# A change to a kernel

A Trainium2 kernel in raw Bass. Each change is traced through the code before it is run; then its result is given, and at the end why.

## The inputs

From the reference program:

~~~python
kernel_name = 'mk_xattn_ffn_d1_seqx_r8_d4f3e3'
~~~

The reference program's inputs, by name, type and shape:

~~~text
x: float32 [8, 56, 256]
ctx_2048: float32 [8, 1500, 256]
mask_BxS2_ik0: int32 [8, 1500]
L0_xattn_Wq: float32 [256, 256]
L0_xattn_bq: float32 [256]
L0_xattn_Wk: float32 [256, 256]
L0_xattn_bk: float32 [256]
L0_xattn_Wv: float32 [256, 256]
L0_xattn_bv: float32 [256]
L0_xattn_Wo: float32 [256, 256]
L0_xattn_bo: float32 [256]
L0_xattn_ln_gamma: float32 [256]
L0_xattn_ln_beta: float32 [256]
L0_xattn_residual_scale: float32 []
L0_ffn_gate_w: float32 [256, 64]
L0_ffn_bias: float32 [64]
L0_ffn_w_gate: float32 [64, 256, 96]
L0_ffn_w_up: float32 [64, 256, 96]
L0_ffn_w_down: float32 [64, 96, 256]
L0_ffn_ws_gate: float32 [256, 96]
L0_ffn_ws_up: float32 [256, 96]
L0_ffn_ws_down: float32 [96, 256]
~~~

## The kernel

This version passes the check below. Parts that the changes do not touch are left out, as marked.

~~~python
from contextlib import ExitStack
import concourse.bass as bass
from concourse import mybir
F32 = mybir.dt.float32
I32 = mybir.dt.int32
BF16 = mybir.dt.bfloat16
F32R = mybir.dt.float32r
ALU = mybir.AluOpType
ACT = mybir.ActivationFunctionType
AX = mybir.AxisListType
B, S, H = 8, 56, 256
NH, HD = 16, 16
# ... lines 13 to 20 left out
NT = 4
TT = TOK // NT
KH = 2
HPH = NH // KH
E, TOPK, F = 64, 6, 96
NG, TOPG = 8, 4
EPG = E // NG
CAP = 2 * (256 * TOPK // E)
SLOT = 64
SCALE = 2.5
GE = 4
GROUPS = E // GE
QUAD = 4
SW = 32
EARLY = NT - 1
# ... lines 36 to 40 left out
def build(nc, x, ctx_in, mask_in, Wq, bq, Wk, bk, Wv, bv, Wo, bo, gamma, beta, rs, gate_w, rbias,
          w_gate, w_up, w_down, ws_gate, ws_up, ws_down, out):
    with ExitStack() as st:
        def sb(name, shape, dt=F32):
            return st.enter_context(nc.sbuf_tensor(name, shape, dt))
        def sem(name):
            return st.enter_context(nc.semaphore(name))
        PS = st.enter_context(nc.psum_tensor("PS", [128, 8, 512], F32))
# ... lines 49 to 51 left out
        before = sb("before", [TT, TT])
        ones = sb("ones", [TT, TT])
        slot_no = sb("slot_no", [TT, SLOT])
        x_sb = sb("x_sb", [TT, NT, H])
# ... lines 56 to 59 left out
        gamma_bc = sb("gamma_bc", [TT, H])
        beta_bc = sb("beta_bc", [TT, H])
        rbias_bc = sb("rbias_bc", [TT, E])
# ... lines 63 to 78 left out
        gate_sb = sb("gate_sb", [128, KH, E])
# ... lines 80 to 91 left out
        mv = sb("mv", [TT, NT, 2])
# ... lines 93 to 95 left out
        rstd = sb("rstd", [TT, NT])
        xn = sb("xn", [TT, NT, H])
# ... lines 98 to 112 left out
        den = sb("den", [TT, NT * NH])
# ... lines 114 to 118 left out
        delta = sb("delta", [TT, NT, H])
        x1 = sb("x1", [TT, NT, H])
        neg = sb("neg", [TT, NT, E])
        score = sb("score", [TT, NT, E])
        biased = sb("biased", [TT, NT, E])
# ... lines 124 to 129 left out
        cand = sb("cand", [TT, NT, E + 8])
        e_left = sb("e_left", [TT, NT, E + 8])
        pick = sb("pick", [TT, NT, E])
        wsum = sb("wsum", [TT, NT])
        wtok = sb("wtok", [TT, NT, E])
        fits = sb("fits", [TT, NT, E])
        slot = sb("slot", [TT, NT, E])
        used = [0, 0]
        xn_hi = place(TT, "p (i d) -> p i d", True, i=NT, d=H)
        xn_lo = place(TT, "p (i d) -> p i d", True, i=NT, d=H)
# ... lines 140 to 149 left out
        w3 = place(TT, "p (i x) -> p i x", i=NT, x=E * 3 // 2).bitcast(BF16).rearrange("p i (e w) -> p i e w", w=3)
# ... lines 151 to 154 left out
        x_first_in, x_in, b_in, mask_in_s, small_in = sem("x_first_in"), sem("x_in"), sem("b_in"), sem("mask_in"), sem("small_in")
        w_in = [sem(f"w_in{w}") for w in range(4)]
        ctx_loaded = [sem(f"ctx_loaded{j}") for j in range(PARTS)]
        ew_loaded = [sem(f"ew_loaded{j}") for j in range(QUAD)]
        out_done = sem("out_done")
        pool_step, dve_step = sem("pool_step"), sem("dve_step")
        ident_ready, pads_ready, consts = sem("ident_ready"), sem("pads_ready"), sem("consts")
        var_ready, rstd_ready = sem("var_ready"), sem("rstd_ready")
        wT_psum, wT_ready, w_lo_ready = sem("wT_psum"), sem("wT_ready"), sem("w_lo_ready")
        xh_ready, xT_psum, xT_ready = sem("xh_ready"), sem("xT_psum"), sem("xT_ready")
        q_psum, q_saved, qT_ready = sem("q_psum"), sem("q_saved"), sem("qT_ready")
        q_first_ready, qbd_ready, mask_ready = sem("q_first_ready"), sem("qbd_ready"), sem("mask_ready")
        cT_psum, cT_hi_ready, cT_ready = sem("cT_psum"), sem("cT_hi_ready"), sem("cT_ready")
        k_psum, kv_psum, k_raw, k_hi_ready, kT_ready, v_ready = (sem("k_psum"), sem("kv_psum"), sem("k_raw"), sem("k_hi_ready"),
                                                         sem("kT_ready"), sem("v_ready"))
        s_psum, exp_done, p_ready, pv_done, o_saved = (sem("s_psum"), sem("exp_done"), sem("p_ready"),
# ... lines 171 to 181 stand in the diff
        hT_psum, hT_ready = sem("hT_psum"), sem("hT_ready")
        z_psum, z_saved, eo_ready = sem("z_psum"), sem("z_saved"), sem("eo_ready")
        combined = sem("combined")
        y_ready = sem("y_ready")
        block = st.enter_context(nc.Block())
        turned_bank = PS[:, 0, 0:KH * 2 * TP].rearrange("p (k c t) -> p k c t", k=KH, c=2)
        key_bank = PS[:, 1, 0:KH * 2 * TPE].rearrange("p (j t) -> p j t", j=KH)
        value_bank = PS[0:TP, 2, :].rearrange("p (c d) -> p c d", c=2)
        spare = PS[:, 0:3:2, :]
        first_pair = PS[:, 6:8, :]
        def score_banks(n):
            return PS[0:TP, 3 + 2 * (n % 2):5 + 2 * (n % 2), 0:HPH * S]
        def y_bank(i):
            return PS[0:TT, i // 2, (i % 2) * H:(i % 2 + 1) * H]
        buf_banks = PS[:, 2:4, 0:2 * GE * CAP].rearrange("p k (g e s) -> p k g e s", g=2, e=GE)
        gu_bank = PS[:, 4, 0:4 * F].rearrange("p (c u f) -> p c u f", c=2, u=2)
        sw_bank = PS[:, 4, 4 * F:4 * F + 12].rearrange("p (c e w) -> p c e w", c=2, e=2)
        hT_bank = PS[0:F, 5, 0:GE * SLOT]
        def after(eng, s, value):
            if isinstance(value, int) and value <= 0:
                return
            eng.wait_ge(s, value)
# ... lines 204 to 210 left out
        def _(sp):
# ... lines 212 to 217 left out
            def load_weight(w, src):
                sp.dma_start(w_raw[:, w], src.rearrange("(o p) k -> p o k", p=128)).then_inc(w_in[w], 16)
            sp.dma_start(x_sb[:, 0:1], x_v[:, 0:1]).then_inc(x_first_in, 16)
# ... lines 221 to 224 left out
            sp.dma_start(x_sb[:, 1:NT], x_v[:, 1:NT]).then_inc(x_in, 16)
# ... lines 226 to 228 left out
            small = ((bo_bc, bo), (gamma_bc, gamma), (beta_bc, beta), (rbias_bc, rbias), (rs_bc, rs))
            for dst, src in small:
                sp.dma_start(dst[:], src.partition_broadcast(TT)).then_inc(small_in, 16)
            sp.dma_start(gate_sb[:], gate_w.rearrange("(k p) e -> p k e", p=128)).then_inc(small_in, 16)
            sp.dma_start(sg_sb[:], ws_gate.rearrange("(k p) e -> p k e", p=128)).then_inc(small_in, 16)
            sp.dma_start(su_sb[:], ws_up.rearrange("(k p) e -> p k e", p=128)).then_inc(small_in, 16)
            sp.dma_start(sd_sb[:], ws_down).then_inc(small_in, 16)
# ... lines 236 to 241 left out
            with sp.Fori(1, GROUPS // QUAD) as q:
# ... lines 243 to 250 left out
        def _(pool):
            done = [0]
            def step(ins):
                done[0] += 1
                ins.then_inc(pool_step, 1)
                pool.wait_ge(pool_step, done[0])
# ... lines 257 to 268 left out
            def inverse_roots(i0, i1, count):
                pool.wait_ge(var_ready, count)
                nc.gpsimd.tensor_tensor(rstd[:, i0:i1], var_eps[:, i0:i1], neg_half[:, i0:i1], ALU.pow).then_inc(rstd_ready, 1)
# ... lines 272 to 274 left out
            step(nc.gpsimd.memset(before[:], 1.0))
            step(nc.gpsimd.affine_select(out=before[:], in_=before[:], compare_op=ALU.is_ge, fill=0.0, base=-1,
                                         pattern=[[1, TT]], channel_multiplier=-1))
            def place_queries(b, halves=(0, 1)):
                for half in halves:
                    nc.gpsimd.tensor_tensor(
                        q_bd[:, b % 2, half],
                        (q_hi, q_lo)[half][:, :, bass.ds(b * S, S)].bitcast(F32).unsqueeze(2).to_broadcast([128, KH, HPH, S]),
                        head_mask[:].unsqueeze(1).unsqueeze(3).to_broadcast([128, KH, HPH, S]),
                        ALU.mult).then_inc(qbd_ready, 1)
            pool.wait_ge(qT_ready, 1)
            place_queries(0, (1,))
            place_queries(1)
            nc.gpsimd.memset(bufT[:], 0.0)
            nc.gpsimd.memset(ones[:], 1.0)
            nc.gpsimd.iota(slot_no[:], pattern=[[1, SLOT]], base=0, channel_multiplier=0,
# ... lines 291 to 309 stand in the diff
                after(pool, gu_psum, g - 1)
                p = put[:, c % 2].bitcast(F32).rearrange("p i e s -> p i (e s)")
                nc.gpsimd.tensor_tensor(put_b[:, c % 2], p, p, ALU.mult).then_inc(putb_ready, 1)
            for c in range(QUAD):
                narrow(c, c)
            with pool.Fori(1, GROUPS // QUAD) as q:
# ... lines 316 to 318 left out
        def _(act):
# ... lines 320 to 325 left out
            def weight_in(w, dst):
                act.wait_ge(wT_psum, w + 1)
                nc.scalar.copy(dst, PS[:, 3 + w % 3, :].rearrange("p (k o) -> p k o", k=KH)).then_inc(wT_ready, 1)
            def turned_rows(i0, i1, banks, psum, count, ready):
                act.wait_ge(psum, count)
                for k in range(KH):
                    nc.scalar.copy(xT[:, k, i0 * TT:i1 * TT], banks[:, k, 0:(i1 - i0) * TT]).then_inc(ready, 1)
            def exp_logits(i0, i1, count):
                act.wait_ge(logit_psum, count)
                nc.scalar.activation(neg[:, i0:i1], PS[0:TT, 0, i0 * E:i1 * E].rearrange("p (i e) -> p i e", i=i1 - i0),
                                     ACT.Exp, scale=-1.0).then_inc(neg_ready, 1)
            def context_hi(n, m):
                act.wait_ge(cT_psum, n + 1)
                after(act, kv_psum, n - 1)
                nc.scalar.copy(cT_hi[:, m % 2, :, :, 0:TP], turned_bank).then_inc(cT_hi_ready, 1)
            def keys_hi(n, m):
                act.wait_ge(k_raw, n + 1)
                after(act, s_psum, n * 2 - 2)
                nc.scalar.copy(kT_hi[:, m % 2], kT[:]).then_inc(k_hi_ready, 1)
            def exps(n, b, c):
                act.wait_ge(s_psum, n + 1)
                after(act, pv_done, n - 2)
# ... lines 348 to 361 left out
            def batch(b, last, beside=nothing, before_it=0):
                for m in range(PAIRS):
                    n = b * PAIRS + m
                    exps(n * 2, b, 2 * m)
                    beside(before_it + m)
# ... lines 367 to 378 left out
            weight_in(3, wT[:, 1])
            act.wait_ge(mask_ready, 1)
            batch(0, False, queries_beside, 0)
            batch(1, False, queries_beside, PAIRS)
            with act.Fori(2, B - 2) as b:
# ... lines 384 to 391 stand in the diff
            def group(g, c):
# ... lines 393 to 399 stand in the diff
                                   ).then_inc(z_saved, 1)
                act.wait_ge(hT_psum, g + 1)
                after(act, z_psum, (g - 1) * 3)
                nc.scalar.copy(hT[:, c % 2], hT_bank).then_inc(hT_ready, 1)
                act.wait_ge(z_psum, g * 3 + 3)
                nc.scalar.copy(eo_hi[:, c % 2], PS[:, 6 + (3 * c + 2) % 2, :].rearrange("p (k d) -> p k d", k=2)
# ... lines 406 to 408 left out
            with act.Fori(1, GROUPS // QUAD) as q:
# ... lines 410 to 412 left out
        def _(dve):
            done = [0]
            def step(ins):
                done[0] += 1
                ins.then_inc(dve_step, 1)
                dve.wait_ge(dve_step, done[0])
            def clean_bounds(dst, src, parts, cols):
                a, m = clean_a[0:parts, 0:cols], clean_m[0:parts, 0:cols]
                nc.vector.tensor_scalar(m, src, 0.0, 0.0, ALU.mult, ALU.is_equal)
                nc.vector.tensor_scalar(a, src, 0.0, LIMIT, ALU.max, ALU.min)
                step(nc.vector.tensor_scalar(dst, src, 0.0, -LIMIT, ALU.min, ALU.max))
            def clean_join(dst, src, parts, cols):
# ... lines 425 to 430 stand in the diff
                step(ins)
                for i in range(i0, i1):
                    ins = nc.vector.bn_aggr(mv[:, i], stats[:, i])
                step(ins)
                nc.vector.tensor_scalar(var_eps[:, i0:i1], mv[:, i0:i1, 1], EPS, None, ALU.add).then_inc(var_ready, 1)
            def normalise(i0, i1, dst, src, count):
                dve.wait_ge(rstd_ready, count)
                for i in range(i0, i1):
                    ins = nc.vector.tensor_scalar(dst[:, i], src[:, i], mv[:, i, 0:1], rstd[:, i:i + 1],
                                                  ALU.subtract, ALU.mult)
                step(ins)
# ... lines 442 to 444 left out
            nc.vector.memset(cand[:, :, E:], TOP_SENTINEL)
            dve.wait_ge(x_first_in, 16)
            moments(0, 1, x_sb)
            normalise(0, 1, xn, x_sb, 1)
            clean_bounds(xh[:, 0], xn[:, 0], TT, H)
            clean_join(xh[:, 0], xn[:, 0], TT, H)
            nc.vector.memset(den[:], 0.0).then_inc(xh_ready, 1)
            for w in range(2):
                dve.wait_ge(wT_ready, w + 2)
                nc.vector.tensor_tensor(wkv_lo[:, w], PS[:, 4 + w, :].rearrange("p (k o) -> p k o", k=KH),
                                        wkv_hi[:, w].bitcast(F32), ALU.subtract).then_inc(w_lo_ready, 1)
            dve.wait_ge(b_in, 48)
            def context_lo(n, m):
                dve.wait_ge(cT_hi_ready, n + 1)
                after(dve, kv_psum, n - 1)
                nc.vector.tensor_tensor(cT_lo[:, m % 2, :, :, 0:TP], turned_bank,
                                        cT_hi[:, m % 2, :, :, 0:TP].bitcast(F32), ALU.subtract).then_inc(cT_ready, 1)
            def keys(n, m):
                dve.wait_ge(k_psum, n + 1)
                after(dve, kT_ready, n)
                nc.vector.tensor_tensor(kT[:], key_bank, bqk[:, 1].unsqueeze(2).to_broadcast([128, KH, 2 * TPE]),
                                        ALU.add).then_inc(k_raw, 1)
            def keys_lo(n, m):
                dve.wait_ge(k_hi_ready, n + 1)
                after(dve, s_psum, n * 2 - 2)
                nc.vector.tensor_tensor(kT_lo[:, m % 2], kT[:], kT_hi[:, m % 2].bitcast(F32),
                                        ALU.subtract).then_inc(kT_ready, 1)
            def values(n, m):
                dve.wait_ge(kv_psum, n + 1)
                after(dve, pv_done, n * 2 - 2)
                nc.vector.tensor_tensor(
                    v_pair[:, m % 2, :, :, 0:HD], value_bank.rearrange("p c (h d) -> p (c h) d", d=HD).rearrange("p (c h) d -> p c h d", c=2),
                    bv_bc[0:TP].rearrange("p (h d) -> p h d", h=NH).unsqueeze(1).to_broadcast([TP, 2, NH, HD]),
                    ALU.add).then_inc(v_ready, 1)
# ... lines 479 to 494 stand in the diff
                step(nc.vector.tensor_scalar(g_off[:, tiles], g_pick[:, tiles], HUGE, -HUGE, ALU.mult, ALU.add))
            def first_best(i0, i1, values, left, width, count):
                for i in range(i0, i1):
                    ins = nc.vector.max(top8[:, i], values[:, i, 0:width])
                step(ins)
                step(nc.vector.memset(top8[:, i0:i1, count:8], TOP_SENTINEL))
# ... lines 501 to 503 left out
            def route_experts(i0, i1):
                n, tiles = i1 - i0, slice(i0, i1)
                cand_g = cand[:, tiles, 0:E].rearrange("p i (k e) -> p i k e", k=NG)
                step(nc.vector.tensor_tensor(cand_g, biased[:, tiles].rearrange("p i (k e) -> p i k e", k=NG),
                                             g_pick[:, tiles].unsqueeze(3).to_broadcast([TT, n, NG, EPG]), ALU.mult))
# ... lines 509 to 518 stand in the diff
                dve.wait_ge(pick_ready, count)
                step(nc.vector.tensor_tensor(wt, sc, pk, ALU.mult))
                step(nc.vector.tensor_reduce(ws, wt, AX.X, ALU.add))
                step(nc.vector.reciprocal(ws, ws))
                step(nc.vector.tensor_tensor(wt, wt, ws.unsqueeze(2).to_broadcast([TT, n, E]), ALU.mult))
                step(nc.vector.tensor_scalar(wt, wt, SCALE, None, ALU.mult))
                rest = wt
                for part in range(3):
                    step(nc.vector.tensor_copy(parts[:, :, :, part], rest))
                    if part < 2:
                        step(nc.vector.tensor_tensor(left, rest, parts[:, :, :, part], ALU.subtract))
# ... lines 530 to 536 stand in the diff
                step(nc.vector.tensor_tensor(fit, fit, pk, ALU.mult))
                step(nc.vector.tensor_tensor(sl, sl, fit, ALU.mult))
                step(nc.vector.tensor_scalar(sl, sl, -1.0, None, ALU.add))
            def clean_bounds2(dst, src, parts, k, cols):
                a, m = (t[0:parts, 0:k * cols].rearrange("p (k c) -> p k c", k=k) for t in (clean_a, clean_m))
                nc.vector.tensor_scalar(m, src, 0.0, 0.0, ALU.mult, ALU.is_equal)
                nc.vector.tensor_scalar(a, src, 0.0, LIMIT, ALU.max, ALU.min)
                step(nc.vector.tensor_scalar(dst, src, 0.0, -LIMIT, ALU.min, ALU.max))
            def clean_join2(dst, src, parts, k, cols):
                a, m = (t[0:parts, 0:k * cols].rearrange("p (k c) -> p k c", k=k) for t in (clean_a, clean_m))
                step(nc.vector.tensor_tensor(dst, dst, a, ALU.add))
                step(nc.vector.copy_predicated(dst, m, src))
            def queries_saved(i0, i1, banks, count):
                dve.wait_ge(q_psum, count)
                for j in range(KH):
                    ins = nc.vector.tensor_scalar(q_raw[:, j, 0:(i1 - i0) * TT], banks[:, j, 0:(i1 - i0) * TT],
                                                  bqk[:, 0, j:j + 1], None, ALU.add).then_inc(q_saved, 1)
                dve.wait_ge(q_saved, KH * count)
            def queries_split(i0, i1):
                cols = slice(i0 * TT, i1 * TT)
                step(nc.vector.tensor_copy(q_hi[:, :, cols], qT[:, :, 0:(i1 - i0) * TT]))
                nc.vector.tensor_tensor(q_lo[:, :, cols], qT[:, :, 0:(i1 - i0) * TT], q_hi[:, :, cols].bitcast(F32),
                                        ALU.subtract).then_inc(qT_ready, 1)
            def attention_output(i0, i1, heads):
                d, r, p = (t[:, i0 * NH:i1 * NH] for t in (den, rden, psum_p))
                step(nc.vector.tensor_copy(d, heads[:, :, HD]))
                step(nc.vector.reciprocal(r, d))
                step(nc.vector.tensor_tensor(p, d, r, ALU.mult))
                step(nc.vector.tensor_scalar(p, p, 1e-8, None, ALU.add))
                step(nc.vector.reciprocal(p, p))
                step(nc.vector.tensor_tensor(r, r, p, ALU.mult))
                nc.vector.tensor_tensor(ao[:, i0:i1].rearrange("p i (h d) -> p (i h) d", d=HD), heads[:, :, 0:HD],
                                        r.unsqueeze(2).to_broadcast([TT, (i1 - i0) * NH, HD]), ALU.mult).then_inc(ao_ready, 1)
            def delta_saved(i0, i1, count):
                dve.wait_ge(od_psum, count)
                for r in range(0, i1 - i0, 2):
                    w = min(2, i1 - i0 - r)
                    ins = nc.vector.tensor_tensor(
                        xn[:, i0 + r:i0 + r + w], spare[0:TT, r // 2, 0:w * H].rearrange("p (i d) -> p i d", i=w),
                        bo_bc[:].unsqueeze(1).to_broadcast([TT, w, H]), ALU.add).then_inc(od_saved, 1)
# ... lines 577 to 581 left out
            def queries_between(u):
                later = ((flat(xh[:, 1:NT]), flat(xn[:, 1:NT])) , (qT[:, :, 0:EARLY * TT], q_raw[:, :, 0:EARLY * TT]))
                if u == 0:
                    dve.wait_ge(x_in, 16)
                    moments(1, NT, x_sb)
                if u == 1:
                    normalise(1, NT, xn, x_sb, 2)
                    clean_bounds(*later[0], TT, EARLY * H)
                if u == 2:
                    clean_join(*later[0], TT, EARLY * H)
                    nc.vector.memset(den[:], 0.0).then_inc(xh_ready, 1)
# ... lines 593 to 597 left out
                    queries_split(1, NT)
            def rest_beside(u):
                if u in (0, 1):
                    dve.wait_ge(oT_psum, u + 1)
                    for r, i in enumerate(((0, 1), (2,))[u]):
                        nc.vector.tensor_copy(o_tok[:, i], spare[0:TT, r].rearrange("p (h x) -> p h x", x=SW)[:, :, 0:HD + 1]
# ... lines 604 to 609 stand in the diff
                    dve.wait_ge(oT_saved, EARLY)
                    attention_output(0, EARLY, o_tok.rearrange("p i h x -> p (i h) x"))
                if u == 2:
                    dve.wait_ge(small_in, 9 * 16)
                    step(nc.vector.tensor_scalar(rs_bc[:], rs_bc[:], 0.0, 0.3, ALU.max, ALU.min))
                if u == 4:
                    dve.wait_ge(od_saved, 2)
                    clean_bounds(d, n, TT, EARLY * H)
                    step(nc.vector.tensor_tensor(d, d, clean_a[0:TT, 0:EARLY * H], ALU.add))
                if u == 5:
                    step(nc.vector.copy_predicated(d, clean_m[0:TT, 0:EARLY * H], n))
# ... lines 621 to 638 stand in the diff
                    more = m + 1 < PAIRS or not last
                    clip(n * 2, 2 * m)
                    beside(before_it + m)
                    if more:
                        keys(n + 1, m + 1)
                        keys_lo(n + 1, m + 1)
                    clip(n * 2 + 1, 2 * m + 1)
                    if m + 2 < PAIRS or not last:
# ... lines 647 to 657 stand in the diff
            clean_join2(qT[:, :, 0:TT], q_raw[:, :, 0:TT], 128, KH, TT)
            queries_split(0, 1)
            dve.wait_ge(pads_ready, 1)
            nc.vector.tensor_tensor(q_bd[:, 0, 0], q_hi[:, :, 0:S].bitcast(F32).unsqueeze(2).to_broadcast([128, KH, HPH, S]),
                                    head_mask[:].unsqueeze(1).unsqueeze(3).to_broadcast([128, KH, HPH, S]),
                                    ALU.mult).then_inc(q_first_ready, 1)
# ... lines 664 to 669 left out
            step(nc.vector.tensor_scalar(sc_scale[:], attend[:], 1.0 / HD ** 0.5, None, ALU.mult))
            nc.vector.tensor_scalar(sc_bias[:], attend[:], 50.0, -50.0, ALU.mult, ALU.add).then_inc(mask_ready, 1)
            context_lo(1, 1)
            batch(0, False, queries_beside, queries_between, 0)
            batch(1, False, queries_beside, queries_between, PAIRS)
            with dve.Fori(2, B - 2) as b:
                batch(b, False)
            batch(B - 2, False, rest_beside, rest_between, 0)
            batch(B - 1, True, rest_beside, rest_between, PAIRS)
# ... lines 679 to 703 stand in the diff
                after(dve, buf_psum, q * (QUAD // 2) + c // 2)
                after(dve, putb_ready, g - 1)
                nc.vector.tensor_tensor(
                    put[:, c % 2], slot_no[:].unsqueeze(1).unsqueeze(1).to_broadcast([TT, NT, GE, SLOT]),
                    slot[:, :, bass.ds(g * GE, GE)].unsqueeze(3).to_broadcast([TT, NT, GE, SLOT]),
                    ALU.is_equal).then_inc(put_ready, 1)
            def gathered(q, c):
                g = q * QUAD + c
                dve.wait_ge(buf_psum, q * (QUAD // 2) + c // 2 + 1)
                after(dve, gu_psum, g - 1)
                nc.vector.tensor_copy(bufT[:, c % 2, :, :, 0:CAP], buf_banks[:, :, c % 2]).then_inc(buf_ready, 1)
            def hidden(g, c):
                dve.wait_ge(actg_ready, g + 1)
                for e in range(2):
                    r = slice(e * SLOT, (e + 1) * SLOT)
                    nc.vector.tensor_reduce(slot_w[r, c % 2], sw_bank[r, :, e, :], AX.X, ALU.add).then_inc(sw_ready, 1)
                dve.wait_ge(sw_ready, g * 2 + 2)
                after(dve, hT_psum, g - 1)
                for p in range(2):
                    nc.vector.scalar_tensor_tensor(out=h_sb[:, c % 2, p], in0=act_g[:, c % 2, p],
                                                   scalar=slot_w[:, c % 2, p:p + 1], in1=gu_bank[:, p, 1, :],
# ... lines 725 to 731 stand in the diff
                for c in range(QUAD):
                    g = q * QUAD + c
                    hidden(g, c)
                    if c % 2 == 1 and (c + 1 < QUAD or not last):
                        gathered(q, c + 1)
                        gathered(q, c + 2)
# ... lines 738 to 743 left out
            token_weights(EARLY, NT, 2)
            nc.vector.memset(den[:], 0.0).then_inc(w3_ready, 1)
            dve.wait_ge(shg_ready, 1)
            nc.vector.tensor_tensor(sh_h, sh_g, PS[0:F, 4, 0:TOK], ALU.mult).then_inc(shh_ready, 1)
            gathered(0, 0)
            gathered(0, 1)
            routes(0, 2)
            quad(0, False)
# ... lines 752 to 758 stand in the diff
        @block.tensor
        def _(pe):
            mm, turn = nc.tensor.matmul, nc.tensor.transpose
            def turn_weight(w):
                pe.wait_ge(w_in[w], 16)
                if w == 3:
                    pe.wait_ge(wT_ready, 1)
                for k in range(KH):
                    for o in range(KH):
                        ins = turn(PS[:, 3 + w % 3, k * H + o * 128:k * H + o * 128 + 128],
                                   w_raw[:, w, o, k * 128:k * 128 + 128], ident[:])
                ins.then_inc(wT_psum, 1)
            def turn_rows(i0, i1, src, banks, s):
                for k in range(KH):
                    for i in range(i0, i1):
                        ins = turn(banks[:, k, (i - i0) * TT:(i - i0 + 1) * TT], src[:, i, k * 128:(k + 1) * 128],
                                   ident[0:TT, 0:TT])
                ins.then_inc(s, 1)
            def queries(i0, i1, banks, count):
                pe.wait_ge(xT_ready, KH * count)
                for j in range(KH):
                    for k in range(KH):
                        ins = mm(banks[:, j, 0:(i1 - i0) * TT], wT[:, 0, k, j * 128:(j + 1) * 128],
                                 xT[:, k, i0 * TT:i1 * TT], start=(k == 0), stop=(k == KH - 1))
                ins.then_inc(q_psum, 1)
            def turn_output(tiles):
                for r, i in enumerate(tiles):
# ... lines 786 to 789 left out
            def project_output(i0, i1, count):
                pe.wait_ge(aoT_ready, KH * count)
                for i in range(i0, i1):
                    r = i - i0
                    for k in range(KH):
                        ins = mm(spare[0:TT, r // 2, (r % 2) * H:(r % 2 + 1) * H], xT[:, k, i * TT:(i + 1) * TT],
                                 wT[:, 1, k, :], start=(k == 0), stop=(k == KH - 1))
                ins.then_inc(od_psum, 1)
            def logits(i0, i1, count):
                pe.wait_ge(xT_ready, KH * count)
                for i in range(i0, i1):
                    for k in range(KH):
                        ins = mm(PS[0:TT, 0, i * E:(i + 1) * E], xT[:, k, i * TT:(i + 1) * TT], gate_sb[:, k, :],
                                 start=(k == 0), stop=(k == KH - 1))
                ins.then_inc(logit_psum, 1)
            def turned(n, m, b):
                after(pe, cT_ready, n)
# ... lines 807 to 814 left out
            def project_keys(n, m):
                pe.wait_ge(cT_ready, n + 1)
                after(pe, k_raw, n)
                hi, lo = (t[:, m % 2].rearrange("p k c t -> p k (c t)") for t in (cT_hi, cT_lo))
                for j in range(KH):
                    js = slice(j * 128, (j + 1) * 128)
                    terms = [(w[:, 0, k, js], c[:, k, :]) for k in range(KH)
                             for w, c in ((wkv_hi, hi), (wkv_hi, lo), (wkv_lo, hi))]
                    for t, (w, c) in enumerate(terms):
                        ins = mm(key_bank[:, j, :], w, c, start=(t == 0), stop=(t == len(terms) - 1))
                ins.then_inc(k_psum, 1)
            def project_values(n, m):
                after(pe, v_ready, n)
                for c in range(2):
# ... lines 829 to 831 left out
                    for t, (x, w) in enumerate(terms):
                        ins = mm(value_bank[:, c, :], x, w, start=(t == 0), stop=(t == len(terms) - 1))
                ins.then_inc(kv_psum, 1)
            def scores(n, c, b):
                after(pe, exp_done, n - 1)
                for j in range(KH):
                    q = [q_bd[:, b % 2, half, j].rearrange("p h s -> p (h s)") for half in range(2)]
                    hi, lo = (t[:, (c // 2) % 2, j, (c % 2) * TPE:(c % 2) * TPE + TP] for t in (kT_hi, kT_lo))
                    mm(score_banks(c)[:, j, :], hi, q[0], start=True, stop=False)
                    mm(score_banks(c)[:, j, :], hi, q[1], start=False, stop=False)
                    ins = mm(score_banks(c)[:, j, :], lo, q[0], start=False, stop=True)
                ins.then_inc(s_psum, 1)
            def weigh_values(n, m):
                pe.wait_ge(p_ready, n + 1)
                for h in range(NH):
                    i, g = h % NT, h // NT
                    ins = mm(PS[32 * i:32 * i + SW, 7, g * S:(g + 1) * S], v_sb[:, m % 4, h, :],
# ... lines 849 to 853 left out
            def queries_beside(u):
                if u == 3:
                    pe.wait_ge(xh_ready, 2)
# ... lines 857 to 864 left out
            def rest_beside(u):
# ... lines 866 to 875 left out
                if u == 9:
                    pe.wait_ge(xh_ready, 3)
                    turn_rows(0, EARLY, xn, spare, xT_psum)
                if u == 10:
                    pe.wait_ge(small_in, 9 * 16)
                    logits(0, EARLY, 3)
            def rest_saved(u):
# ... lines 883 to 886 left out
                if u == 4:
                    pe.wait_ge(od_saved, 2)
                if u == 9:
                    pe.wait_ge(xT_ready, KH * 3)
            def batch(b, last, beside=nothing, saved=nothing, before_it=0):
# ... lines 892 to 896 left out
                for m in range(PAIRS):
# ... lines 898 to 901 left out
                    if beside is not nothing:
                        pe.wait_ge(cT_ready, min(n + 2, B * PAIRS))
                        pe.wait_ge(v_ready, n + 1)
                    beside(before_it + m)
                    if more:
                        project_keys(n + 1, m + 1)
                    if m == 1:
                        after(pe, o_saved, b)
# ... lines 910 to 914 left out
                    saved(before_it + m)
# ... lines 916 to 924 left out
            pe.wait_ge(xh_ready, 1)
# ... lines 926 to 947 left out
            def shared(i0, i1):
                for u, w in enumerate((sg_sb, su_sb)):
                    for k in range(KH):
                        ins = mm(PS[0:F, 3 + u, i0 * TT:i1 * TT], w[:, k, :], xT[:, k, i0 * TT:i1 * TT],
                                 start=(k == 0), stop=(k == KH - 1))
# ... lines 953 to 966 stand in the diff
            shared(EARLY, NT)
            positions(EARLY, NT, 2)
            def gather(g):
                pe.wait_ge(put_ready, g + 2)
                after(pe, buf_ready, g)
                for k in range(KH):
                    for i in range(NT):
                        for part in (xn_hi, xn_lo):
                            ins = mm(PS[:, 2 + k, 0:2 * GE * CAP], part[:, i, k:H:KH], put[:, :, i, :, 0:CAP],
                                     start=(i == 0 and part is xn_hi), stop=(i == NT - 1 and part is xn_lo))
                ins.then_inc(buf_psum, 1)
            def gate_up(g, c, q):
                pe.wait_ge(buf_ready, g + 1)
                pe.wait_ge(ew_loaded[c], (q + 1) * 48)
                after(pe, h_ready, g * 2)
                for p in range(2):
                    for k in range(KH):
                        for e in range(2):
                            mm(gu_bank[e * SLOT:(e + 1) * SLOT, p], bufT[:, c % 2, k, 2 * p + e, :],
                               wgu_sb[:, c, 2 * p + e, :, k, :], start=(k == 0), stop=(k == KH - 1), skip_group_check=True)
                pe.wait_ge(putb_ready, g + 1)
                for p in range(2):
                    for i in range(NT):
                        ins = mm(sw_bank[:, p].rearrange("p e w -> p (e w)"), put_b[:, c % 2, i, 2 * p * SLOT:2 * (p + 1) * SLOT],
# ... lines 991 to 993 left out
            def turn_put(g, c):
                for p in range(2):
                    if p == 0:
                        after(pe, z_saved, g * 3 - 1)
                    else:
                        after(pe, eo_ready, g)
                    for i in range(NT):
                        ins = turn(PS[:, 6 + (3 * c + p) % 2, :].bitcast(BF16)[:, i * TT:(i + 1) * TT],
                                   put_b[:, c % 2, i, 2 * p * SLOT:2 * (p + 1) * SLOT], ident_b[0:TT, 0:TT])
                    ins.then_inc(z_psum, 1)
            def turn_hidden(g, c):
                pe.wait_ge(h_ready, g * 2 + 2)
                after(pe, hT_ready, g)
# ... lines 1007 to 1009 left out
            def down(g, c):
                pe.wait_ge(hT_ready, g + 1)
                pe.wait_ge(z_saved, g * 3 + 1)
                for e in range(GE):
                    r = SLOT * (e % 2)
                    ins = mm(PS[r:r + SLOT, 6 + (3 * c + 2) % 2, (e // 2) * H:(e // 2 + 1) * H],
# ... lines 1016 to 1029 stand in the diff
                    gate_up(g, c, q)
# ... lines 1031 to 1039 stand in the diff
            gather(0)
            pe.wait_ge(shh_ready, 1)
            for i in range(NT):
                mm(y_bank(i), sh_h[:, i * TT:(i + 1) * TT], sd_sb[:], start=(i % 2 == 0), stop=False, skip_group_check=True)
            pe.wait_ge(w3_ready, 1)
            quad(0, True, False)
            with pe.Fori(1, GROUPS // QUAD - 1) as q:
                quad(q, False, False)
            quad(GROUPS // QUAD - 1, False, True)
            combine(GROUPS - 1, QUAD - 1)
# ... lines 1050 to 1069 left out
~~~

## The check

Each version is built for the chip and then run in the instruction-level simulator with its race detector on. The run must end, and the outputs must be finite and agree with the reference within bounds. A version can fail by a data race, a semaphore race, a deadlock, NaN or inf, wrong values, a read of memory that it has not written, or a refusal by the build. The simulator fills memory that was never written with NaN and refuses most reads of bytes that still belong to an earlier tile. The race detector takes semaphore waits and drains, with what follows from them, as order. Queue order serves between TensorE's matmuls and transposes, except in the row-tile case below; on another engine it does not order a compute instruction's write after an earlier compute instruction's read, whatever the distance. It also counts as data races, when nothing orders them, two engines on one PSUM bank and 32-partition quadrant, reads included; two matmuls from different row tiles of one tiling mode into one bank and quadrant; and two Pool instructions in which different Q7 cores both read or both write the same 16 partitions, the cores being counted from each operand's start partition. A wait on an engine's compute instruction covers its earlier compute instructions. Most reads of SBUF or PSUM bytes last written under another tensor's name are refused, padding included.

## Change 1, to the kernel above

~~~diff
--- before.py
+++ after.py
@@ -171,11 +171,11 @@
                                                        sem("pv_done"), sem("o_saved"))
         oT_psum, oT_saved, ao_ready, aoT_psum, aoT_ready = (sem("oT_psum"), sem("oT_saved"), sem("ao_ready"),
                                                             sem("aoT_psum"), sem("aoT_ready"))
-        od_psum, od_saved, delta_ready, x1_ready = sem("od_psum"), sem("od_saved"), sem("delta_ready"), sem("x1_ready")
+        od_psum, od_saved, xb_ready = sem("od_psum"), sem("od_saved"), sem("xb_ready")
         logit_psum, neg_ready = sem("logit_psum"), sem("neg_ready")
         sh_psum, shg_ready, shh_ready = sem("sh_psum"), sem("shg_ready"), sem("shh_ready")
         pick_ready, pos_psum, w3_ready = sem("pick_ready"), sem("pos_psum"), sem("w3_ready")
-        xs_ready = sem("xs_ready")
+        xn_hi_ready, xs_ready = sem("xn_hi_ready"), sem("xs_ready")
         put_ready, putb_ready = sem("put_ready"), sem("putb_ready")
         buf_psum, buf_ready = sem("buf_psum"), sem("buf_ready")
         gu_psum, actg_ready, sw_ready, h_ready = sem("gu_psum"), sem("actg_ready"), sem("sw_ready"), sem("h_ready")
@@ -291,19 +291,22 @@
                            allow_small_or_imprecise_dtypes=True).then_inc(consts, 1)
             inverse_roots(1, NT, 2)
             pool.wait_ge(qT_ready, 2)
+            pool.wait_ge(small_in, 9 * 16)
+            nc.gpsimd.tensor_tensor(x_sb[:], x_sb[:], beta_bc[:].unsqueeze(1).to_broadcast([TT, NT, H]), ALU.add
+                                    ).then_inc(xb_ready, 1)
             with pool.Fori(2, B) as b:
                 pool.wait_ge(s_psum, b * CH - CH)
                 place_queries(b)
             inverse_roots(0, EARLY, 3)
-            early = slice(0, EARLY)
-            pool.wait_ge(delta_ready, 1)
-            for src, by in ((xn, gamma_bc), (xn, beta_bc)):
-                step(nc.gpsimd.tensor_tensor(xn[:, early], src[:, early], by[:].unsqueeze(1).to_broadcast([TT, EARLY, H]),
-                                             ALU.mult if by is gamma_bc else ALU.add))
-            nc.gpsimd.tensor_tensor(x1[:, early], x_sb[:, early], xn[:, early], ALU.add).then_inc(x1_ready, 1)
             inverse_roots(0, EARLY, 4)
+            def token_rest(i0, i1, count):
+                pool.wait_ge(xn_hi_ready, count)
+                nc.gpsimd.tensor_tensor(xn_lo[:, i0:i1], xn[:, i0:i1], xn_hi[:, i0:i1].bitcast(F32),
+                                        ALU.subtract).then_inc(xs_ready, 1)
+            token_rest(0, EARLY, 1)
             inverse_roots(EARLY, NT, 5)
             inverse_roots(EARLY, NT, 6)
+            token_rest(EARLY, NT, 2)
             def narrow(g, c):
                 pool.wait_ge(put_ready, g + 1)
                 after(pool, z_psum, (g - 2) * 3 + 2)
@@ -384,8 +387,13 @@
                 batch(b, False)
             batch(B - 2, False, rest_beside, 0)
             batch(B - 1, True, rest_beside, PAIRS)
+            def token_hi(i0, i1, count):
+                act.wait_ge(xh_ready, count)
+                nc.scalar.copy(xn_hi[:, i0:i1], xn[:, i0:i1]).then_inc(xn_hi_ready, 1)
+            token_hi(0, EARLY, 3)
             turned_rows(EARLY, NT, spare, aoT_psum, 2, aoT_ready)
             turned_rows(EARLY, NT, spare, xT_psum, 4, xT_ready)
+            token_hi(EARLY, NT, 4)
             exp_logits(EARLY, NT, 2)
             act.wait_ge(sh_psum, 2)
             nc.scalar.activation(sh_g, PS[0:F, 3, 0:TOK], ACT.Silu).then_inc(shg_ready, 1)
@@ -393,7 +401,7 @@
                 act.wait_ge(gu_psum, g + 1)
                 after(act, h_ready, (g - 1) * 2)
                 nc.scalar.activation(act_g[:, c % 2], gu_bank[:, :, 0, :], ACT.Silu).then_inc(actg_ready, 1)
-                after(act, combined, g - 1)
+                after(act, combined, (g - 1) * 2)
                 for p in range(2):
                     act.wait_ge(z_psum, g * 3 + p + 1)
                     nc.scalar.copy(putT[:, c % 2, p], PS[:, 6 + (3 * c + p) % 2, 0:TOK // 2].bitcast(BF16)
@@ -425,6 +433,17 @@
                 a, m = clean_a[0:parts, 0:cols], clean_m[0:parts, 0:cols]
                 step(nc.vector.tensor_tensor(dst, dst, a, ALU.add))
                 step(nc.vector.copy_predicated(dst, m, src))
+            def add_delta(i0, i1, count):
+                for i in range(i0, i1):
+                    ins = nc.vector.scalar_tensor_tensor(out=xn[:, i], in0=delta[:, i], scalar=mv[:, i, 0:1], in1=gamma_bc[:],
+                                                         op0=ALU.subtract, op1=ALU.mult)
+                step(ins)
+                dve.wait_ge(xb_ready, 1)
+                dve.wait_ge(rstd_ready, count)
+                for i in range(i0, i1):
+                    ins = nc.vector.scalar_tensor_tensor(out=x1[:, i], in0=xn[:, i], scalar=rstd[:, i:i + 1], in1=x_sb[:, i],
+                                                         op0=ALU.mult, op1=ALU.add)
+                step(ins)
             def moments(i0, i1, src):
                 for i in range(i0, i1):
                     ins = nc.vector.bn_stats(stats[:, i], src[:, i])
@@ -479,16 +498,19 @@
             def clip(n, c):
                 dve.wait_ge(exp_done, n + 1)
                 nc.vector.tensor_scalar(p_sb[:, c % 3], p_sb[:, c % 3], EXP_MIN, EXP_MAX, ALU.max, ALU.min).then_inc(p_ready, 1)
-            def route_groups(i0, i1, count):
+            def sigmoids(i0, i1, count):
                 n, tiles = i1 - i0, slice(i0, i1)
                 dve.wait_ge(neg_ready, count)
                 step(nc.vector.tensor_scalar(neg[:, tiles], neg[:, tiles], 1.0, None, ALU.add))
                 step(nc.vector.reciprocal(score[:, tiles], neg[:, tiles]))
                 step(nc.vector.tensor_tensor(biased[:, tiles], score[:, tiles], rbias_bc[:].unsqueeze(1).to_broadcast([TT, n, E]), ALU.add))
+            def group_bests(i0, i1):
                 for i in range(i0, i1):
                     for k in range(NG):
                         ins = nc.vector.max(top_g[:, i, k], biased[:, i, k * EPG:(k + 1) * EPG])
                 step(ins)
+            def pick_groups(i0, i1):
+                tiles = slice(i0, i1)
                 step(nc.vector.tensor_tensor(gsc[:, tiles, 0:NG], top_g[:, tiles, :, 0], top_g[:, tiles, :, 1], ALU.add))
                 first_best(i0, i1, gsc, g_left, NG, TOPG)
                 step(nc.vector.tensor_scalar(g_pick[:, tiles], g_left[:, tiles, 0:NG], TAKEN, None, ALU.is_equal))
@@ -509,10 +531,6 @@
                 step(nc.vector.tensor_tensor(cand_g, cand_g, g_off[:, tiles].unsqueeze(3).to_broadcast([TT, n, NG, EPG]), ALU.add))
                 first_best(i0, i1, cand, e_left, E, TOPK)
                 nc.vector.tensor_scalar(pick[:, tiles], e_left[:, tiles, 0:E], TAKEN, None, ALU.is_equal).then_inc(pick_ready, 1)
-            def token_parts(i0, i1):
-                tiles = slice(i0, i1)
-                step(nc.vector.tensor_copy(xn_hi[:, tiles], xn[:, tiles]))
-                nc.vector.tensor_tensor(xn_lo[:, tiles], xn[:, tiles], xn_hi[:, tiles].bitcast(F32), ALU.subtract).then_inc(xs_ready, 1)
             def token_weights(i0, i1, count):
                 n = i1 - i0
                 sc, pk, wt, ws, left, parts = (t[:, i0:i1] for t in (score, pick, wtok, wsum, w_rest, w3))
@@ -530,7 +548,7 @@
                         rest = left
             def token_slots(i0, i1, count):
                 dve.wait_ge(pos_psum, count)
-                pos = PS[0:TT, 7, i0 * E:i1 * E].rearrange("p (i e) -> p i e", i=i1 - i0)
+                pos = PS[0:TT, 7 - i0 // EARLY, i0 * E:i1 * E].rearrange("p (i e) -> p i e", i=i1 - i0)
                 fit, sl, pk = (t[:, i0:i1] for t in (fits, slot, pick))
                 nc.vector.tensor_scalar(fit, pos, float(CAP), None, ALU.is_lt)
                 step(nc.vector.tensor_scalar(sl, pos, 1.0, None, ALU.add))
@@ -604,6 +622,8 @@
                                               ).then_inc(oT_saved, 1)
                 if u == 4:
                     delta_saved(0, EARLY, 1)
+                if u == 11:
+                    group_bests(0, EARLY)
             def rest_between(u):
                 d, n = flat(delta[:, 0:EARLY]), flat(xn[:, 0:EARLY])
                 if u == 1:
@@ -621,18 +641,16 @@
                     step(nc.vector.tensor_scalar(d, d, rs_bc[:, 0:1], None, ALU.mult))
                     moments(0, EARLY, delta)
                 if u == 6:
-                    normalise(0, EARLY, xn, delta, 3)
-                    nc.vector.memset(den[:], 0.0).then_inc(delta_ready, 1)
+                    add_delta(0, EARLY, 3)
                 if u == 7:
-                    dve.wait_ge(x1_ready, 1)
                     moments(0, EARLY, x1)
                 if u == 8:
                     normalise(0, EARLY, xn, x1, 4)
                     nc.vector.memset(den[:], 0.0).then_inc(xh_ready, 1)
                 if u == 10:
-                    route_groups(0, EARLY, 1)
+                    sigmoids(0, EARLY, 1)
                 if u == 11:
-                    route_experts(0, EARLY)
+                    pick_groups(0, EARLY)
             def batch(b, last, beside=nothing, between=nothing, before_it=0):
                 for m in range(PAIRS):
                     n = b * PAIRS + m
@@ -647,11 +665,11 @@
                         context_lo(n + 2, m + 2)
                     if more:
                         values(n + 1, m + 1)
+                    between(before_it + m)
                     if m == PAIRS - 1:
                         dve.wait_ge(pv_done, b * CH + CH)
                         nc.vector.tensor_copy(o_all[:, :, b, :], PS[:, 7, 0:NT * S].rearrange("p (g s) -> p g s", g=NT)
                                               ).then_inc(o_saved, 1)
-                    between(before_it + m)
             context_lo(0, 0)
             queries_saved(0, 1, first_pair, 1)
             clean_bounds2(qT[:, :, 0:TT], q_raw[:, :, 0:TT], 128, KH, TT)
@@ -679,25 +697,23 @@
             d, n = delta[:, EARLY], xn[:, EARLY]
             dve.wait_ge(oT_psum, 3)
             attention_output(EARLY, NT, spare[0:TT, 0].rearrange("p (h x) -> p h x", x=SW))
-            token_parts(0, EARLY)
-            token_weights(0, EARLY, 1)
+            route_experts(0, EARLY)
             delta_saved(EARLY, NT, 2)
             dve.wait_ge(od_saved, 3)
             clean_bounds(d, n, TT, H)
             clean_join(d, n, TT, H)
             step(nc.vector.tensor_scalar(d, d, rs_bc[:, 0:1], None, ALU.mult))
             moments(EARLY, NT, delta)
-            normalise(EARLY, NT, xn, delta, 5)
-            step(nc.vector.tensor_tensor(n, n, gamma_bc[:], ALU.mult))
-            step(nc.vector.tensor_tensor(n, n, beta_bc[:], ALU.add))
-            step(nc.vector.tensor_tensor(x1[:, EARLY], x_sb[:, EARLY], n, ALU.add))
+            add_delta(EARLY, NT, 5)
             moments(EARLY, NT, x1)
             normalise(EARLY, NT, xn, x1, 6)
             nc.vector.memset(den[:], 0.0).then_inc(xh_ready, 1)
-            token_parts(EARLY, NT)
             token_slots(0, EARLY, 1)
-            route_groups(EARLY, NT, 2)
+            sigmoids(EARLY, NT, 2)
+            group_bests(EARLY, NT)
+            pick_groups(EARLY, NT)
             route_experts(EARLY, NT)
+            token_weights(0, EARLY, 1)
             token_slots(EARLY, NT, 2)
             def routes(q, c):
                 g = q * QUAD + c
@@ -725,7 +741,7 @@
                                                    op0=ALU.mult, op1=ALU.mult).then_inc(h_ready, 1)
             def outputs_lo(g, c):
                 dve.wait_ge(z_saved, g * 3 + 3)
-                after(dve, combined, g - 1)
+                after(dve, combined, (g - 1) * 2)
                 nc.vector.tensor_tensor(eo_lo[:, c % 2], PS[:, 6 + (3 * c + 2) % 2, :].rearrange("p (k d) -> p k d", k=2),
                                         eo_hi[:, c % 2].bitcast(F32), ALU.subtract).then_inc(eo_ready, 1)
             def quad(q, last):
@@ -752,7 +768,7 @@
             with dve.Fori(1, GROUPS // QUAD - 1) as q:
                 quad(q, False)
             quad(GROUPS // QUAD - 1, True)
-            dve.wait_ge(combined, GROUPS)
+            dve.wait_ge(combined, GROUPS * 2)
             for i in range(2):
                 nc.vector.tensor_tensor(y_sb[:, 2 * i:2 * i + 2], PS[0:TT, i, :].rearrange("p (i d) -> p i d", i=2),
                                         x1[:, 2 * i:2 * i + 2], ALU.add).then_inc(y_ready, 1)
@@ -953,14 +969,15 @@
                 ins.then_inc(sh_psum, 1)
             def positions(i0, i1, count):
                 pe.wait_ge(consts, 1)
-                pe.wait_ge(pick_ready, count)
                 for i in range(i0, i1):
                     for j in range(i + 1):
-                        ins = mm(PS[0:TT, 7, i * E:(i + 1) * E], before[:] if j == i else ones[:], pick[:, j, :],
+                        if j == i0:
+                            pe.wait_ge(pick_ready, count)
+                        ins = mm(PS[0:TT, 7 - i // EARLY, i * E:(i + 1) * E], before[:] if j == i else ones[:], pick[:, j, :],
                                  start=(j == 0), stop=(j == i))
                 ins.then_inc(pos_psum, 1)
+            positions(0, EARLY, 1)
             shared(0, EARLY)
-            positions(0, EARLY, 1)
             pe.wait_ge(xh_ready, 4)
             turn_rows(EARLY, NT, xn, spare, xT_psum)
             logits(EARLY, NT, 4)
@@ -1016,14 +1033,14 @@
                              hT[:, c % 2, e * SLOT:(e + 1) * SLOT], wd_sb[:, c, e, :],
                              start=True, stop=True, skip_group_check=True)
                 ins.then_inc(z_psum, 1)
-            def combine(g, c):
+            def combine(g, c, halves=(0, 1)):
                 pe.wait_ge(eo_ready, g + 1)
-                for p in range(2):
+                for p in halves:
                     for i in range(NT):
                         for part in (eo_hi, eo_lo):
                             ins = mm(y_bank(i), putT[:, c % 2, p, i * TT:(i + 1) * TT], part[:, c % 2, p, :],
                                      start=False, stop=True, skip_group_check=True)
-                ins.then_inc(combined, 1)
+                    ins.then_inc(combined, 1)
             def quad(q, first, last):
                 for c in range(QUAD):
                     g = q * QUAD + c
@@ -1031,9 +1048,11 @@
                     turn_put(g, c)
                     if c % 2 == 1 and (c + 1 < QUAD or not last):
                         gather(g + 1)
+                    if c % 2 == 0 and (c > 0 or not first):
+                        combine(g - 1, c + 1, (0,))
                     turn_hidden(g, c)
                     if c > 0 or not first:
-                        combine(g - 1, c + 1)
+                        combine(g - 1, c + 1, (1,) if c % 2 == 0 else (0, 1))
                     down(g, c)
             pe.wait_ge(xs_ready, 2)
             pe.wait_ge(shg_ready, 1)
~~~

### Trace

**Step 1. Hunks in order.**
- Semaphores: `delta_ready` and `x1_ready` go; `xb_ready` and `xn_hi_ready` come.
- Pool: `x_sb += beta_bc` in place; the gamma/beta/x1 work goes; `token_rest` writes `xn_lo`.
- ACT: `token_hi` writes `xn_hi`; the `combined` threshold becomes `(g - 1) * 2`.
- DVE: `add_delta` is added; `route_groups` is split into `sigmoids`, `group_bests`, `pick_groups`; `token_parts` goes; `token_slots` reads bank `7 - i0 // EARLY`.
- DVE `batch`: `between` now precedes the `o_all` copy. The tail is reordered and `token_weights(0, EARLY, 1)` moves later. The `combined` thresholds double.
- PE: `positions` uses banks 7 and 6, with the pick wait inside the loop; `positions(0, ...)` precedes `shared(0, ...)`; `combine` runs by halves with one increment per half.

**Step 2. In-place `x_sb`.** Does Pool overwrite values DVE still needs? DVE reads `x_sb` in `moments(0,1)`, `normalise(0,1)`, `moments(1,NT)` and `normalise(1,NT)`. Pool waits `qT_ready` 2, raised by the second `queries_split(1, NT)`, which DVE issues after all four. A wait on it covers the earlier reads, and DVE's `x_in` wait carries the DMA order. `beta_bc` needs `small_in`: five small loads plus gate, sg, su and sd make 9, so 144 is the full total. Both operands are SBUF, legal on Pool. The printed small loads have no wait in front of them; lines 226 to 228 are left out.

**Step 3. `add_delta` arithmetic and counts.** The first pass gives `(delta - mean) * gamma` in `xn`; the second gives `xn * rstd + (x + beta)` in `x1`. That equals the old gamma, beta, x sequence. `var_ready` is raised by moments for x tile 0, x rest, delta early, x1 early, delta last, x1 last: 1 to 6. The calls ask `rstd_ready` 3, 4, 5, 6, matching Pool's `inverse_roots` order. `gamma_bc` is covered by DVE's `small_in` wait at u=2. The second pass waits `xb_ready` 1.

**Step 4. Overwrites around `add_delta`.** The first loop ends with `step(ins)`, so the reads of `mv` and `delta` are finished before `moments(..., x1)` rewrites `mv`. The second loop also ends in a step, before `normalise` rewrites `xn`. Pool rewrites `rstd` only after `var_ready` 4, behind that step. `var_eps` is rewritten after DVE waited for `rstd_ready` 3. With the removed Pool block go the `delta_ready` and `x1_ready` waits; both producer and consumer are now DVE.

**Step 5. `xn_hi` and `xn_lo`.** ACT waits `xh_ready` 3 (u=8 memset, behind the stepped `normalise`) and copies tiles 0 to 2. Pool waits `xn_hi_ready` 1, subtracts, and raises `xs_ready`. Tile 3 uses `xh_ready` 4 and `xn_hi_ready` 2. PE waits `xs_ready` 2, which also carries ACT's writes. Could DVE overwrite `xn` under these reads? `delta_saved(EARLY, NT)`, `add_delta` and `normalise` then touch only `xn[:, 3]`, and its last write precedes `xh_ready` 4. Nothing printed writes `xn` afterwards.

**Step 6. Reused bytes under `xn_hi`.** `place` and its backing buffers are left out. The write moves from DVE, behind its `pv_done` waits, to ACT, directly after its last batch. ACT's last `exps` has waited for the last `s_psum`, so every PE read of the queries and keys is over. The final `weigh_values` reads are not covered by a printed ACT wait. Whether the arena overlaps those cannot be told; this remains a residual risk.

**Step 7. Pool progress.** `token_rest(0, ...)` sits before `inverse_roots(EARLY, NT, 5)`. It needs ACT to finish its batches, which need from Pool only work issued before it: the queries placed, the `x_sb` add and `inverse_roots` 3 and 4 among it. ACT's `token_hi(0)` needs u=8 from DVE, already issued by the end of the batches. No cycle appears.

**Step 8. `between` before the `o_all` copy.** Affected trips are m = PAIRS-1. With u reaching 11 over two batches, PAIRS is 6, so u = 5 and 11. `rest_between(5)` and `pick_groups` contain no cross-engine wait. In `queries_between`, lines 593 to 597 are left out. PE asks for `o_saved` of batch b at m=1 of batch b, an earlier batch's copy, so a query wait there does not depend on the delayed copy. The copy still precedes the next batch's DVE work.

**Step 9. Routing split.** `sigmoids` runs at between(10), `group_bests` at beside(11), `pick_groups` at between(11), `route_experts` after the batches. Each intermediate ends in a step. `pick_ready` 1 now follows the last `o_all` copy on DVE, so PE's write of bank 7 in `positions(0, EARLY, 1)` is ordered behind that read.

**Step 10. `positions`.** For i=0..2 the bank is 7, and j=0 meets the wait for 1 before any read. For i=3 the bank is 6; j=0,1,2 read picks already covered by count 1, and j=3 waits for 2. Start at j=0, stop at j=3: one group. Does bank 6 still have a reader? Its last was an odd score chunk read by ACT; the completed attention output, through `p_ready` and `pv_done`, precedes `xh_ready` 4. DVE reading bank 7 for tiles 0 to 2 now meets PE in bank 6, a different bank. `token_slots(3,4)` selects 7-1=6, columns 192 to 255, the same place.

**Step 11. Bank 6 afterwards.** `turn_put(0,0)` writes bank 6 with no `z_saved` wait for g=0. PE has passed `put_ready` 2, whose producers follow `token_slots(EARLY, NT, 2)` and its steps on DVE. Closed.

**Step 12. Weights moved.** `token_weights(0, EARLY, 1)` still sees `score` and `pick` for tiles 0 to 2. `w3_ready` is raised later, and PE waits for it before `quad`.

**Step 13. `combine`.** At g=1,c=1: both halves of group 0 in one call, `combined` 2. At g=2,c=2: half 0 early, half 1 after `turn_hidden`, reaching 4. At g=4,c=0 the slot is (0+1)%2 = 1, matching c=3. The final call raises it to 32, and DVE waits `GROUPS * 2` = 32. Before group g reuses slot c%2, group g-2 must be finished: (g-1) groups give 2(g-1). For g=1 the threshold is 0 and `after` skips it. Does the early half wait on something new? It wants `eo_ready` g, already waited for by `turn_put` at p=1. No cycle.

**Step 14. Operand rules.** The `scalar_tensor_tensor` operands are all SBUF starting at partition 0, with `[P,1]` fp32 scalars, which the Trainium skill's VectorE page allows as scalar operands. ACT's copy and Pool's subtract stay in SBUF.

**Step 15. Weighing.** No printed line yields a fault. The riskiest new access is ACT's early write of `xn_hi`: its read side is closed by `act.wait_ge(xh_ready, count)`, while the arena below it is unseen. Next is Pool's in-place `x_sb`, closed by `pool.wait_ge(qT_ready, 2)`. A pass is expected; if it fails, a data race on the placed bytes is the likeliest form.

Verdict before the run: it passes the check (chance of passing: 77 in 100).

### Result

The version passed the check.

## Why change 1 passed

A near version failed with a data race:

~~~text
PsumBankConflict: PSUM bank conflict (core 0): PE WRITE(PS) and the earlier DVE READ(PS) both use PSUM bank 7, partitions 0-31, and nothing orders them: the earlier instruction is DVE instruction #465 and engine PE is only synchronized with DVE instructions through #463.
Prior Instruction I-1921 : DVE TensorScalarPtr out=[dt.float32@slot_set:[[256, 112], [1, 192]]] in=[dt.float32@PS_set+3584:[[4096, 112], [1, 192]], 1] op0=AluOpType.add reverse0=False op1=AluOpType.bypass reverse1=False apply_transpose=False is_tensor_scalar_addr=False is_scalar_tensor_tensor=False is_tensor_tensor_scan=False negate_second_output=False  update:S[dve_step]++1
[cut]
~~~

From that version to this one:

~~~diff
--- before.py
+++ after.py
@@ -549,5 +549,5 @@
             def token_slots(i0, i1, count):
                 dve.wait_ge(pos_psum, count)
-                pos = PS[0:TT, 7, i0 * E:i1 * E].rearrange("p (i e) -> p i e", i=i1 - i0)
+                pos = PS[0:TT, 7 - i0 // EARLY, i0 * E:i1 * E].rearrange("p (i e) -> p i e", i=i1 - i0)
                 fit, sl, pk = (t[:, i0:i1] for t in (fits, slot, pick))
                 nc.vector.tensor_scalar(fit, pos, float(CAP), None, ALU.is_lt)
@@ -974,5 +974,5 @@
                         if j == i0:
                             pe.wait_ge(pick_ready, count)
-                        ins = mm(PS[0:TT, 7, i * E:(i + 1) * E], before[:] if j == i else ones[:], pick[:, j, :],
+                        ins = mm(PS[0:TT, 7 - i // EARLY, i * E:(i + 1) * E], before[:] if j == i else ones[:], pick[:, j, :],
                                  start=(j == 0), stop=(j == i))
                 ins.then_inc(pos_psum, 1)
~~~

The change could most easily have broken at PSUM bank 7. In `positions`, the `pick_ready` wait now sits at `if j == i0`. For tile 3 (`i0` = 3), the matmuls for j = 0, 1 and 2 therefore write before PE waits for `pick_ready` 2. The last printed DVE wait PE has passed by then is `xh_ready` 4, and on DVE `token_slots(0, EARLY, 1)` comes after that memset.

The near version kept tile 3 in bank 7. Its message names a DVE read at `PS_set+3584` (7 × 512) of 192 columns (3 × 64) with op add. That is the `sl` line of `token_slots(0, EARLY, 1)`, instruction #465. PE was synchronized only through #463, likely the memset that raises `xh_ready` to 4.

Here both sides use `7 - i // EARLY` and `7 - i0 // EARLY`. Tiles 0 to 2 stay in bank 7 and tile 3 moves to bank 6, so the overlapping accesses never share a bank. Before the change, the `pick_ready` wait stood ahead of every matmul. `pick_ready` 2 follows `token_slots(0, EARLY, 1)` on DVE, which protected bank 7.

The rule is in the check's text and the message. The PSUM page agrees: two engines on one bank and quadrant at once is a hardware error, even at different columns.

The trace in hindsight. The forecast was right. Step 10 decided it: "DVE reading bank 7 for tiles 0 to 2 now meets PE in bank 6, a different bank." It noted that only j = 3 of tile 3 waits for 2, but not that the old wait ahead of every matmul had ordered PE behind DVE's bank 7 reads, and step 15 did not rank this among its riskiest accesses. Recounted: 9 × 16 = 144, `var_ready` 1 to 6, and `combined` 16 × 2 = 32. Step 6 left the bytes under `xn_hi` open because the arena is not printed; the pass settles that for the simulator only. Step 8's "PAIRS is 6" is inferred from u reaching 11. Step 11 rests on partly left-out lines for the producers of `put_ready`.

To carry over. When a semaphore wait is moved into a matmul loop so that some matmuls start earlier, list which other engine's accesses to that PSUM bank the old wait also ordered. Then check that the early matmuls write a different bank or are ordered by another wait.
